# A change to a kernel

A Trainium2 kernel in Tile for eight cores. Each change is traced through the code before it is run; then its result is given, and at the end why.

## The inputs

From the reference program:

~~~python
kernel_name = 'mk_early_fusion_d1_tok_img512_r4_9b5503'
~~~

The reference program's inputs, by name, type and shape, before any split over the cores:

~~~text
x: bfloat16 [16, 3, 224, 224]
txt: bfloat16 [16, 128, 128]
L0_tok_W_main: bfloat16 [64, 768]
L0_tok_b_main: bfloat16 [64]
L0_tok_W_sx: bfloat16 [16, 768]
L0_tok_b_sx: bfloat16 [16]
L0_tok_W_sy: bfloat16 [16, 768]
L0_tok_b_sy: bfloat16 [16]
L0_tok_ln_g: bfloat16 [128]
L0_tok_ln_b: bfloat16 [128]
L0_attn_Wq: bfloat16 [128, 128]
L0_attn_Wk: bfloat16 [128, 128]
L0_attn_Wv: bfloat16 [128, 128]
L0_attn_gn_weight: bfloat16 [128]
L0_attn_gn_bias: bfloat16 [128]
L0_ffn_gate_w: bfloat16 [8, 128]
L0_ffn_w1: bfloat16 [8, 512, 128]
L0_ffn_w2: bfloat16 [8, 128, 512]
L0_ffn_w3: bfloat16 [8, 512, 128]
L0_ffn_sw1: bfloat16 [512, 128]
L0_ffn_sw2: bfloat16 [128, 512]
~~~

## The kernel

This version passes the check below.

~~~python
import numpy as np
import concourse.bass as bass
import concourse.tile as tile
from concourse import mybir
from concourse.libnrt import (
    PhysicalAddress,
    get_dma_mask_from_physical,
    logical_to_physical_core_id,
)
DT = mybir.dt
F32, F32R, BF16, FP16 = DT.float32, DT.float32r, DT.bfloat16, DT.float16
ACTF = mybir.ActivationFunctionType
ALU = mybir.AluOpType
AX = mybir.AxisListType
EPS = 1e-5
S = 324
NI = 196
CK = [(0, 98), (98, 98), (196, 128)]
CAP = 192
HC = 96
NSLOT = 8 * CAP
GROUP = [list(range(8))]
_ALL8 = ("core_a", "core_b", "hbm")
def input_shard_spec():
    return {
        "x": (_ALL8, None, None, None),
        "txt": (_ALL8, None, None),
        "L0_ffn_w1": (_ALL8, None, None),
        "L0_ffn_w2": (_ALL8, None, None),
        "L0_ffn_w3": (_ALL8, None, None),
    }
def _tables():
    D = 128
    sv = (np.arange(0, D, 2, dtype=np.float64) + 0.4 * D) / (1.4 * D)
    sc = sv[None] ** (np.arange(S)[:, None] / 512.0)
    fr = 1.0 / 10000.0 ** (np.arange(64) / 64.0)
    ang = np.arange(S)[:, None] * fr[None]
    sin = np.repeat(np.sin(ang) * sc, 2, -1)
    cos = np.repeat(np.cos(ang) * sc, 2, -1)
    sin[:, 0::2] *= -1.0
    dec = np.broadcast_to(0.9 ** np.arange(S)[None, :], (128, S))
    p = np.arange(128)
    gavg = (p[:, None] // 16 == p[None, :] // 16) / 16.0
    ident = np.eye(128)
    vdec = np.stack([0.9 ** -(float(s0) + p) for s0, _ in CK], 1)
    phi = ((p % 64 < 48) & (p % 16 >= 8)).astype(float)[:, None]
    plo = ((p % 64 < 48) & (p % 16 < 8)).astype(float)[:, None]
    even = ((p // 16) % 2 == 0).astype(float)[:, None]
    prow = np.stack([p + float(HC) * k for k in range(16)], 1)
    valid = np.stack([(p < CK[j % 3][1]).astype(float) for j in range(6)], 1)
    a1 = np.concatenate([phi, plo, even, 1 - even, prow, valid, vdec, ident - 1.0 / 128, ident - gavg, gavg, ident], 1).astype(np.float32)
    a2 = np.concatenate([cos.T, sin.T, dec], 1).astype(np.float32)
    cmask = (p[:, None] <= p[None, :]).astype(float)
    bdiag = (p[:, None] // 16 == p[None, :] // 16).astype(float)
    lstrict = (p[:, None] < p[None, :]).astype(float)
    b = np.concatenate([cmask, bdiag, lstrict], 1).astype(np.float32)
    iota = np.broadcast_to(np.arange(NSLOT)[None, :], (128, NSLOT)).astype(np.float16)
    return a1, a2, b, iota, np.eye(128).astype(np.float16)
def kernel(tc, ins, outs):
    import ml_dtypes
    nc = tc.nc
    out = outs[0]
    ta1, ta2, tb, tiota, tid16 = _tables()
    d_a1 = nc.inline_tensor(ta1, name="tab_a1")
    d_a2 = nc.inline_tensor(ta2, name="tab_a2")
    d_b = nc.inline_tensor(tb.astype(ml_dtypes.bfloat16), name="tab_b")
    d_idb = nc.inline_tensor(np.eye(128).astype(ml_dtypes.bfloat16), name="tab_idb")
    d_iota = nc.inline_tensor(tiota, name="tab_iota")
    d_id16 = nc.inline_tensor(tid16, name="tab_id16")
    from contextlib import ExitStack
    with ExitStack() as st:
        P = st.enter_context(tc.tile_pool(name="p", bufs=1))
        W2 = st.enter_context(tc.tile_pool(name="w2", bufs=2))
        R = st.enter_context(tc.tile_pool(name="r", bufs=6, space=bass.MemoryType.PSUM))
        FP = st.enter_context(tc.tile_pool(name="fp", bufs=1, space=bass.MemoryType.PSUM))
        est = ExitStack()
        E = est.enter_context(tc.tile_pool(name="e", bufs=1))
        def bank(dtype=F32, n=512):
            return R.tile([128, n], dtype, name="bk", tag="bk")
        nc.scalar.preload_act_table_set("natural_log_exp_and_others")
        X = E.tile([128, 14, 224], BF16, name="X")
        WN = E.tile([96, 4, 16, 16], BF16, name="WN")
        IDB_ = P.tile([128, 128], BF16, name="IDB")
        IDB = IDB_[:]
        A1 = P.tile([128, ta1.shape[1]], F32, name="A1")
        A2 = P.tile([128, 3, S], F32, name="A2")
        B_ = P.tile([128, 384], BF16, name="B_")
        txt = P.tile([128, 2, 128], BF16, name="txt")
        nc.vector.memset(WN[:, 3, :, :], 0.0)
        def loadx(eng, b, c):
            eng.dma_start(X[64 * b + 16 * c : 64 * b + 16 * c + 16, :, :], ins["x"][b, c].rearrange("(n p) w -> p n w", p=16))
        nc.sync.dma_start(IDB_[:], d_idb[:, :])
        nc.scalar.dma_start(WN[0:64, 0:3], ins["L0_tok_W_main"][:, :].rearrange("o (c p q) -> o c p q", c=3, p=16))
        nc.scalar.dma_start(WN[64:80, 0:3], ins["L0_tok_W_sx"][:, :].rearrange("o (c p q) -> o c p q", c=3, p=16))
        wsy = ins["L0_tok_W_sy"][:, :].rearrange("o (c p q) -> o c p q", c=3, p=16)
        for k in range(2):
            nc.scalar.dma_start(WN[80:96, 0:3, 8 * k : 8 * k + 8], wsy[:, :, 8 - 8 * k : 16 - 8 * k])
        nc.sync.dma_start(A1[:], d_a1[:, :])
        for c in range(3):
            loadx(nc.sync, 0, c)
        nc.gpsimd.dma_start(txt[:], ins["txt"][:, :, :].rearrange("b t d -> t b d"))
        for c in range(3):
            loadx(nc.gpsimd if c else nc.scalar, 1, c)
        nc.sync.dma_start(A2[:], d_a2[:, :].rearrange("p (a s) -> p a s", a=3))
        rows5 = E.tile([5, 128], BF16, name="rows5")
        for name, row, lo, hi in [
            ("L0_tok_b_main", 0, 0, 64),
            ("L0_tok_b_sx", 0, 64, 80),
            ("L0_tok_b_sx", 0, 80, 96),
            ("L0_tok_b_sy", 0, 96, 112),
            ("L0_tok_b_sy", 0, 112, 128),
            ("L0_tok_ln_g", 1, 0, 128),
            ("L0_tok_ln_b", 2, 0, 128),
            ("L0_attn_gn_weight", 3, 0, 128),
            ("L0_attn_gn_bias", 4, 0, 128),
        ]:
            nc.sync.dma_start(rows5[row : row + 1, lo:hi], ins[name][:].rearrange("(o p) -> o p", o=1))
        qkv = P.tile([128, 3, 128], BF16, name="qkv")
        for i, nm in ((1, "L0_attn_Wk"), (0, "L0_attn_Wq"), (2, "L0_attn_Wv")):
            nc.gpsimd.dma_start(qkv[:, i, :], ins[nm][:, :])
        nc.sync.dma_start(B_[:], d_b[:, :])
        w1n = E.tile([128, 4, 128], BF16, name="w1n")
        w3n = E.tile([128, 4, 128], BF16, name="w3n")
        w2n = E.tile([128, 512], BF16, name="w2n")
        nc.gpsimd.dma_start(w1n[:], ins["L0_ffn_w1"][0].rearrange("(c p) d -> p c d", p=128))
        nc.gpsimd.dma_start(w3n[:], ins["L0_ffn_w3"][0].rearrange("(c p) d -> p c d", p=128))
        nc.gpsimd.dma_start(w2n[:], ins["L0_ffn_w2"][0])
        gw = P.tile([8, 128], BF16, name="gw")
        nc.sync.dma_start(gw[:], ins["L0_ffn_gate_w"][:, :])
        s1n = E.tile([128, 4, 128], BF16, name="s1n")
        s2n = E.tile([128, 512], BF16, name="s2n")
        nc.sync.dma_start(s1n[:], ins["L0_ffn_sw1"][:, :].rearrange("(c p) d -> p c d", p=128))
        nc.sync.dma_start(s2n[:], ins["L0_ffn_sw2"][:, :])
        iota = P.tile([128, NSLOT], FP16, name="iota")
        nc.sync.dma_start(iota[:], d_iota[:, :])
        id16 = P.tile([128, 128], FP16, name="id16")
        nc.sync.dma_start(id16[:], d_id16[:, :])
        PHI, PLO, EVEN, ODD = (A1[:, i : i + 1] for i in range(4))
        PROW = A1[:, 4:20]
        VALID = A1[:, 20:26]
        VDEC = A1[:, 26:29]
        CEN, CGR, GAVG, ID32 = (A1[:, 29 + 128 * i : 29 + 128 * i + 128] for i in range(4))
        CMASK, BDIAG, LSTR = (B_[:, 128 * i : 128 * i + 128] for i in range(3))
        onesr = P.tile([128, 128], F32R, name="onesr")
        ones32 = P.tile([128, 128], F32, name="ones32")
        nc.vector.memset(ones32[:], 1.0 / 128.0)
        nc.vector.tensor_copy(onesr[:], ones32[:])
        onesb = P.tile([128, 128], BF16, name="onesb")
        nc.vector.memset(onesb[:], 1.0)
        epsc = P.tile([128, 1], F32, name="epsc")
        nc.vector.memset(epsc[:], EPS)
        U = E.tile([128, 16, 128], BF16, name="U")
        XS = E.tile([128, 16, 32], BF16, name="XS")
        YS = E.tile([128, 32, 32], BF16, name="YS")
        nc.vector.memset(U[:, :, 64:96], 0.0)
        nc.vector.memset(XS[:], 0.0)
        nc.vector.memset(YS[:], 0.0)
        VX = P.tile([128, 6, 288], F32, name="VX")
        nc.gpsimd.memset(VX[:].rearrange("p a b -> p (a b)"), 0.0)
        class Stream:
            pass
        def mkstream(name, n, nb, b0, s0, chunks):
            s = Stream()
            s.name, s.n, s.nb, s.b0, s.s0, s.chunks = name, n, nb, b0, s0, chunks
            for t, dt in (("HT", F32), ("XH", BF16), ("XL", BF16), ("KN", F32), ("Q", F32), ("QE", F32), ("QO", F32)):
                setattr(s, t, P.tile([128, n], dt, name=f"{t}_{name}"))
            return s
        ST = mkstream("t", 256, 2, 0, NI, [(0, 128, 0, 2), (128, 128, 1, 2)])
        SI = [mkstream(f"i{b}", NI, 1, b, 0, [(0, 98, b, 0), (98, 98, b, 1)]) for b in range(2)]
        def rows(s, name, dtype=F32, k=1):
            nm = f"{name}_{'t' if s is ST else 'i'}"
            return W2.tile([128, k * s.n], dtype, name=nm, tag=nm, bufs=1 if s is ST else 2)
        def rstd(dst, var):
            nc.scalar.activation(dst, var, ACTF.Ln, bias=epsc[:])
            nc.scalar.activation(dst, dst, ACTF.Exp, scale=-0.5)
        def var_rstd(s, sq, avg):
            vp = bank()
            nc.tensor.matmul(vp[:, 0 : s.n], avg, sq[:], start=True, stop=True)
            rs = rows(s, "rs")
            rstd(rs[:], vp[:, 0 : s.n])
            return rs
        def front(s, src, bc):
            n = s.n
            cp = bank()
            nc.tensor.matmul(cp[:, 0:n], CEN, src, start=True, stop=True)
            sq = rows(s, "sq", F32R)
            if bc is None:
                nc.scalar.activation(sq[:], cp[:, 0:n], ACTF.Square)
            else:
                nc.scalar.activation(sq[:], cp[:, 0:n], ACTF.Square, bias=bc)
            yield
            rs = var_rstd(s, sq, onesr[:])
            x = rows(s, "x")
            if bc is None:
                nc.vector.tensor_tensor(x[:], cp[:, 0:n], rs[:], ALU.mult)
            else:
                nc.vector.scalar_tensor_tensor(x[:], cp[:, 0:n], bc, rs[:], ALU.add, ALU.mult)
            nc.vector.tensor_copy(s.XH[:], x[:])
            nc.gpsimd.tensor_tensor(s.XL[:], x[:], s.XH[:], ALU.subtract)
            yield
            pk, pq, pv = bank(), bank(), bank()
            for pp, i in ((pk, 1), (pq, 0)):
                for a, w in enumerate((qkv[:, i, :], qkvs[:, i, :])):
                    for xx in (s.XH, s.XL):
                        nc.tensor.matmul(pp[:, a * n : a * n + n], w, xx[:], start=(xx is s.XH), stop=(xx is s.XL), skip_group_check=True)
            for k, (c0, m, b, ci) in enumerate(s.chunks):
                for xx in (s.XH, s.XL):
                    nc.tensor.matmul(pv[0:m, 128 * k : 128 * k + 128], xx[:, c0 : c0 + m], qkv[:, 2, :], start=(xx is s.XH), stop=(xx is s.XL), skip_group_check=True)
            cs = A2[:, 0:2, s.s0 : s.s0 + n // s.nb]
            if s.nb == 2:
                cs = cs.unsqueeze(2).to_broadcast([128, 2, 2, 128])
            def split(ap):
                if s.nb == 2:
                    return ap.rearrange("p (a b t) -> p a b t", a=2, b=2)
                return ap.rearrange("p (a t) -> p a t", a=2)
            abk = rows(s, "abk", k=2)
            nc.vector.tensor_tensor(split(abk[:]), split(pk[:, 0 : 2 * n]), cs, ALU.mult)
            abq = rows(s, "abq", k=2)
            nc.vector.tensor_tensor(split(abq[:]), split(pq[:, 0 : 2 * n]), cs, ALU.mult)
            s.R = rows(s, "r")
            nc.gpsimd.tensor_tensor(s.R[:], abq[:, 0:n], abq[:, n : 2 * n], ALU.add)
            yield
            kc = bank()
            nc.tensor.matmul(kc[:, 0:n], CGR, abk[:, 0:n], start=True, stop=False)
            nc.tensor.matmul(kc[:, 0:n], CGR, abk[:, n : 2 * n], start=False, stop=True)
            ksq = rows(s, "sq", F32R)
            nc.scalar.activation(ksq[:], kc[:, 0:n], ACTF.Square)
            yield
            krs = var_rstd(s, ksq, gavr[:])
            nc.vector.scalar_tensor_tensor(s.KN[:], kc[:, 0:n], bias32[:, 3:4], krs[:], ALU.mult, ALU.mult)
            nc.gpsimd.tensor_scalar(s.KN[:], s.KN[:], 1.0, bias32[:, 4:5], ALU.mult, ALU.add)
            for k, (c0, m, b, ci) in enumerate(s.chunks):
                vt = VX[0:m, 3 * b + ci, :].rearrange("p (r x) -> p r x", r=2)[:, :, 0:128].rearrange("p r (g h) -> p r g h", g=4)[:, :, :, 0:16]
                nc.scalar.activation(vt, pv[0:m, 128 * k : 128 * k + 128].rearrange("p (g r h) -> p r g h", g=4, r=2), ACTF.Copy, scale=VDEC[0:m, ci : ci + 1])
            yield
        def query(s):
            q = rows(s, "qs")
            nc.scalar.activation(q[:], s.R[:], ACTF.Silu)
            dec = A2[:, 2, s.s0 : s.s0 + s.n // s.nb]
            if s.nb == 2:
                nc.vector.tensor_tensor(s.Q[:].rearrange("p (b t) -> p b t", b=2), q[:].rearrange("p (b t) -> p b t", b=2), dec.unsqueeze(1).to_broadcast([128, 2, 128]), ALU.mult)
            else:
                nc.vector.tensor_tensor(s.Q[:], q[:], dec, ALU.mult)
            nc.gpsimd.tensor_scalar(s.QE[:], s.Q[:], EVEN, 1.0, ALU.mult, ALU.mult)
            nc.gpsimd.tensor_scalar(s.QO[:], s.Q[:], ODD, 1.0, ALU.mult, ALU.mult)
        ops = [FP.tile([128, 512], F32, name=f"op{b}", tag=f"fp{b}") for b in range(2)]
        zb = P.tile([128, 128], BF16, name="zb")
        nc.vector.memset(zb[:], 0.0)
        zx = P.tile([1, 384], BF16, name="zx")
        nc.vector.memset(zx[:], 0.0)
        def clear(ap, n):
            nc.tensor.matmul(ap[:, 0:n], zb[0:1, :], zx[:, 0:n], start=True, stop=False, skip_group_check=True)
        def residual(s, c0, m, b, ci):
            s0 = CK[ci][0]
            for xx in (s.XH, s.XL):
                nc.tensor.matmul(ops[b][:, s0 : s0 + m], IDB, xx[:, c0 : c0 + m], start=False, stop=False, skip_group_check=True)
        def scores(s):
            nm = f"sc_{'t' if s is ST else 'i'}"
            m = s.chunks[0][1]
            sc = W2.tile([128, 4, 4, m], F32, name=nm, tag=nm, bufs=1 if s is ST else 2)
            sps = [bank() for _ in range(4)]
            for k, (c0, _, _, _) in enumerate(s.chunks):
                for par, qq in enumerate((s.QE, s.QO)):
                    o = (2 * k + par) * m
                    for g in range(4):
                        nc.tensor.matmul(
                            sps[g][0:m, o : o + m], s.KN[32 * g : 32 * g + 32, c0 : c0 + m], qq[32 * g : 32 * g + 32, c0 : c0 + m],
                            start=True, stop=True, skip_group_check=True,
                        )
            for g in range(4):
                nc.vector.tensor_tensor(
                    sc[0:m, g, :, :],
                    sps[g][0:m, 0 : 4 * m].rearrange("p (k s) -> p k s", k=4),
                    CMASK[0:m, 0:m].unsqueeze(1).to_broadcast([m, 4, m]),
                    ALU.mult,
                )
            return sc
        def attend(sc, k, m, b, ci, last):
            s0 = CK[ci][0]
            for par in range(2):
                for g in range(4):
                    nc.tensor.matmul(
                        ops[b][32 * g : 32 * g + 32, s0 : s0 + m],
                        VX[0:m, 3 * b + ci, 128 * par + 32 * g : 128 * par + 32 * g + 32],
                        sc[0:m, g, 2 * k + par, :],
                        start=False, stop=(last and par == 1), skip_group_check=True,
                    )
        def states(b):
            s = SI[b]
            ktp = bank()
            for k in range(2):
                nc.tensor.transpose(ktp[0:98, 128 * k : 128 * k + 128], s.KN[:, 98 * k : 98 * k + 98], ID32)
            kt = rows(s, "kt", k=2)
            nc.scalar.copy(kt[0:98, 0:256], ktp[0:98, 0:256])
            stp = bank()
            def vfull(ci):
                return VX[0:98, 3 * b + ci, :].rearrange("p (r x) -> p r x", r=2)[:, :, 0:128].rearrange("p r (g h) -> p g r h", g=4)[:, :, :, 0:16]
            for k in range(2):
                for j in range(k + 1):
                    nc.tensor.matmul(stp[:, 128 * k : 128 * k + 128], kt[0:98, 128 * j : 128 * j + 128], vfull(j), start=(j == 0), stop=(j == k))
            ss = W2.tile([128, 2, 128], F32, name="ss", tag="ss")
            nc.vector.tensor_tensor(ss[:], stp[:, 0:256].rearrange("p (k d) -> p k d", k=2), BDIAG.unsqueeze(1).to_broadcast([128, 2, 128]), ALU.mult)
            return ss
        def cross(ss, s, c0, m, b, ci):
            s0 = CK[ci][0]
            for g in range(4):
                nc.tensor.matmul(
                    ops[b][32 * g : 32 * g + 32, s0 : s0 + m],
                    ss[:, ci - 1, 32 * g : 32 * g + 32],
                    s.Q[:, c0 : c0 + m],
                    start=False, stop=True, skip_group_check=True,
                )
        for b in range(2):
            tp = bank()
            nc.tensor.matmul(tp[:, 0:128], txt[:, b, :], IDB, start=True, stop=True)
            nc.scalar.copy(ST.HT[:, 128 * b : 128 * b + 128], tp[:, 0:128])
        WQ = E.tile([96, 16, 2, 64], BF16, name="WQ")
        wsrc = WN[:].rearrange("o c p q -> o q (c p)")
        for dup in range(2):
            nc.vector.tensor_copy(WQ[:, 0:8, dup, :], wsrc[:, 0:8, :])
            nc.scalar.copy(WQ[:, 8:16, dup, :], wsrc[:, 8:16, :])
        qkvs = P.tile([128, 2, 128], BF16, name="qkvs")
        for i in (1, 0):
            nc.gpsimd.tensor_copy(qkvs[:, i, 0::2], qkv[:, i, 1::2])
            nc.gpsimd.tensor_copy(qkvs[:, i, 1::2], qkv[:, i, 0::2])
        gavr = P.tile([128, 128], F32R, name="gavr")
        nc.gpsimd.tensor_copy(gavr[:], GAVG)
        tft = front(ST, ST.HT[:], None)
        next(tft)
        for k in range(2):
            tp = bank(BF16, 1024)
            tv = tp[:, 0:768].rearrange("p (q o) -> p q o", q=8)
            for i in range(8):
                nc.tensor.transpose(tv[:, i, :], WQ[:, 8 * k + i, :, :].rearrange("o a b -> o (a b)"), IDB_[0:96, 0:96])
            sx, sy = tv[:, :, 64:80], tv[:, :, 80:96]
            q0 = 8 * k
            nc.vector.tensor_copy(U[:, q0 : q0 + 8, 0:64], tv[:, :, 0:64])
            if k == 0:
                nc.vector.tensor_copy(U[:, 8:16, 64:80], sx)
                nc.scalar.copy(XS[:, 8:16, 16:32], sx)
            else:
                nc.vector.tensor_copy(U[:, 0:8, 80:96], sx)
                nc.scalar.copy(XS[:, 0:8, 0:16], sx)
            nc.vector.tensor_scalar(U[:, q0 : q0 + 8, 96:112], sy, PHI, None, ALU.mult)
            nc.vector.tensor_scalar(U[:, q0 : q0 + 8, 112:128], sy, PLO, None, ALU.mult)
            nc.scalar.activation(YS[:, q0 : q0 + 8, 0:16], sy, ACTF.Copy, scale=PLO)
            nc.scalar.activation(YS[:, 16 + q0 : 24 + q0, 16:32], sy, ACTF.Copy, scale=PHI)
        bias32 = P.tile([128, 8], F32, name="bias32")
        next(tft)
        tk = [bank(), bank()]
        def win(b, nh0, nh1, nw0, nw1, q):
            return X[64 * b : 64 * b + 48, nh0:nh1, 16 * nw0 + q : 16 * (nw1 - 1) + q + 1 : 16]
        def tko(b, lo, hi, nh0, nh1, nw0, nw1):
            return tk[b][lo:hi, 0:NI].rearrange("p (n w) -> p n w", n=14)[:, nh0:nh1, nw0:nw1]
        def tokenize(q):
            for b in range(2):
                nc.tensor.matmul(tko(b, 0, 128, 0, 14, 0, 14), U[64 * b : 64 * b + 48, q, :], win(b, 0, 14, 0, 14, q), start=(q == 0), stop=False, skip_group_check=True)
            last = q == 15
            for b in range(2):
                pr = slice(64 * b, 64 * b + 48)
                if q < 8:
                    nc.tensor.matmul(tko(b, 64, 96, 0, 14, 0, 13), XS[pr, q, :], win(b, 0, 14, 1, 14, q), start=False, stop=False, skip_group_check=True)
                else:
                    nc.tensor.matmul(tko(b, 64, 96, 0, 14, 1, 14), XS[pr, q, :], win(b, 0, 14, 0, 13, q), start=False, stop=last, skip_group_check=True)
                nc.tensor.matmul(tko(b, 96, 128, 0, 13, 0, 14), YS[pr, q, :], win(b, 1, 14, 0, 14, q), start=False, stop=False, skip_group_check=True)
                nc.tensor.matmul(tko(b, 96, 128, 1, 14, 0, 14), YS[pr, 16 + q, :], win(b, 0, 13, 0, 14, q), start=False, stop=last, skip_group_check=True)
        for q in range(8):
            tokenize(q)
        tp = bank()
        nc.tensor.matmul(tp[:, 0:5], rows5[:], IDB_[0:5, 0:5], start=True, stop=True)
        nc.vector.tensor_copy(bias32[:, 0:5], tp[:, 0:5])
        tp = bank()
        nc.tensor.matmul(tp[:, 0:1], CEN, bias32[:, 2:3], start=True, stop=True)
        nc.vector.tensor_copy(bias32[:, 5:6], tp[:, 0:1])
        next(tft)
        for q in range(8, 16):
            tokenize(q)
        next(tft)
        wmine = E.tile([128, 1536], BF16, name="wmine")
        for g, wsb in enumerate([w1n[:].rearrange("p c d -> p (c d)"), w3n[:].rearrange("p c d -> p (c d)"), w2n[:]]):
            tp = bank(BF16, 1024)
            for c in range(4):
                nc.tensor.transpose(tp[:, 128 * c : 128 * c + 128], wsb[:, 128 * c : 128 * c + 128], IDB)
            nc.scalar.copy(wmine[:, 512 * g : 512 * g + 512], tp[:, 0:512])
        WE = P.tile([128, 8, 1536], BF16, name="WE")
        with tc.collective(replica_groups=GROUP, shared_outs=[WE[:]], sems=1) as cc:
            inc = cc.remote_dma_broadcast_einops(WE[:], wmine[:], remote_sem=cc.sems[0], repeat="R p f -> S p R f")
            cc.wait_inc(cc.sems[0], inc, acquire=[WE[:]])
        z = [None, None]
        def tokln(s):
            b = s.b0
            t = rows(s, "t")
            nc.vector.tensor_scalar(t[:], tk[b][:, 0:NI], bias32[:, 0:1], None, ALU.add)
            cp = bank()
            nc.tensor.matmul(cp[:, 0:NI], CEN, t[:], start=True, stop=True)
            sq = rows(s, "sq", F32R)
            nc.scalar.activation(sq[:], cp[:, 0:NI], ACTF.Square)
            yield
            rs = var_rstd(s, sq, onesr[:])
            z[b] = rows(s, "z")
            nc.vector.scalar_tensor_tensor(z[b][:], cp[:, 0:NI], bias32[:, 1:2], rs[:], ALU.mult, ALU.mult)
            nc.gpsimd.tensor_scalar(s.HT[:], z[b][:], 1.0, bias32[:, 2:3], ALU.mult, ALU.add)
            yield
        g0, g1 = tokln(SI[0]), tokln(SI[1])
        next(g0)
        next(g1)
        next(tft)
        next(g0)
        next(g1)
        sw1T = P.tile([128, 512], BF16, name="sw1T")
        sw2T = P.tile([128, 512], BF16, name="sw2T")
        for dst, wsb in ((sw1T, s1n[:].rearrange("p c d -> p (c d)")), (sw2T, s2n[:])):
            tp = bank(BF16, 1024)
            for c in range(4):
                nc.tensor.transpose(tp[:, 128 * c : 128 * c + 128], wsb[:, 128 * c : 128 * c + 128], IDB)
            nc.scalar.copy(dst[:], tp[:, 0:512])
        est.close()
        L = st.enter_context(tc.tile_pool(name="l", bufs=1, reuse_waits="tile"))
        f0 = front(SI[0], z[0][:], bias32[:, 5:6])
        f1 = front(SI[1], z[1][:], bias32[:, 5:6])
        for _ in range(3):
            next(f0)
            next(f1)
        for _ in range(2):
            next(f0)
            next(f1)
        for s in (SI[0], SI[1], ST):
            query(s)
        nc.scalar.preload_act_table_set("natural_log_exp_and_others")
        gsum = P.tile([8, 1], F32, name="gsum")
        gc = P.tile([8, 128], F32, name="gc")
        gT = P.tile([128, 8], F32, name="gT")
        nc.vector.tensor_reduce(gsum[:], gw[:], AX.X, ALU.add)
        nc.vector.tensor_scalar(gsum[:], gsum[:], 1.0 / 128.0, None, ALU.mult)
        nc.vector.tensor_scalar(gc[:], gw[:], gsum[:], None, ALU.subtract)
        tp = bank()
        nc.tensor.transpose(tp[:, 0:8], gc[:], ID32[0:8, 0:8])
        nc.vector.tensor_copy(gT[:], tp[:, 0:8])
        H2 = [P.tile([128, S], F32, name=f"H2_{b}") for b in range(2)]
        X2 = P.tile([128, 2, S], BF16, name="X2")
        sc_t = [None, None]
        for b in range(2):
            s = SI[b]
            clear(ops[b], S)
            for ch in s.chunks:
                residual(s, *ch)
            residual(ST, *ST.chunks[b])
        sst = [None, None]
        for b in range(2):
            sst[b] = states(b)
        for b in range(2):
            s = SI[b]
            sc = scores(s)
            attend(sc, 0, 98, b, 0, True)
            cross(sst[b], s, *s.chunks[1])
            attend(sc, 1, 98, b, 1, True)
            nc.vector.scalar_tensor_tensor(H2[b][:, 0:NI], ops[b][:, 0:NI], 0.0, s.HT[:], ALU.max, ALU.add)
        sct = scores(ST)
        for b in range(2):
            cross(sst[b], ST, *ST.chunks[b])
            attend(sct, b, 128, b, 2, True)
            nc.vector.scalar_tensor_tensor(H2[b][:, NI:S], ops[b][:, NI:S], 0.0, ST.HT[:, 128 * b : 128 * b + 128], ALU.max, ALU.add)
        lg = bank()
        x2r = P.tile([128, 6, 128], BF16, name="x2r")
        for b in range(2):
            for ci, (s0, n) in enumerate(CK):
                j = 3 * b + ci
                nc.tensor.matmul(lg[:, 8 * j : 8 * j + 8], H2[b][:, s0 : s0 + 128], gT[:], start=True, stop=True)
        def ln2(b):
            cp = bank()
            nc.tensor.matmul(cp[:, 0:S], CEN, H2[b][:], start=True, stop=True)
            sq = W2.tile([128, S], F32R, name="sq2", tag="sq2")
            nc.scalar.activation(sq[:], cp[:, 0:S], ACTF.Square)
            vp = bank()
            nc.tensor.matmul(vp[:, 0:S], onesr[:], sq[:], start=True, stop=True)
            rs = W2.tile([128, S], F32, name="rs2", tag="rs2")
            rstd(rs[:], vp[:, 0:S])
            nc.vector.tensor_tensor(X2[:, b, :], cp[:, 0:S], rs[:], ALU.mult)
            xp = bank(BF16, 1024)
            for ci, (s0, n) in enumerate(CK):
                nc.tensor.transpose(xp[:, 128 * ci : 128 * ci + 128], X2[:, b, s0 : s0 + 128], IDB)
            nc.scalar.copy(x2r[:, 3 * b : 3 * b + 3, :], xp[:, 0:384].rearrange("p (a d) -> p a d", a=3))
        for b in range(2):
            ln2(b)
        lgv = lg[:, 0:48].rearrange("p (j e) -> p j e", e=8)
        def small(name, shape, dtype=F32):
            return P.tile(shape, dtype, name=name)
        mx = small("mx", [128, 6])
        nc.vector.tensor_reduce(mx[:], lgv, AX.X, ALU.max)
        oh = small("oh", [128, 6, 8])
        nc.vector.tensor_tensor(oh[:], lgv, mx[:].unsqueeze(2).to_broadcast([128, 6, 8]), ALU.is_ge)
        pri = small("pri", [128, 8])
        for e in range(8):
            nc.vector.memset(pri[:, e : e + 1], float(8 - e))
        nc.vector.tensor_tensor(oh[:], oh[:], pri[:].unsqueeze(1).to_broadcast([128, 6, 8]), ALU.mult)
        nc.vector.tensor_reduce(mx[:], oh[:], AX.X, ALU.max)
        nc.vector.tensor_tensor(mx[:], mx[:], VALID, ALU.mult)
        ohb = small("ohb", [128, 6, 8], BF16)
        nc.vector.tensor_tensor(ohb[:], pri[:].unsqueeze(1).to_broadcast([128, 6, 8]), mx[:].unsqueeze(2).to_broadcast([128, 6, 8]), ALU.is_equal)
        rk = bank()
        nc.tensor.matmul(rk[:, 0:48], LSTR, ohb[:].rearrange("p j e -> p (j e)"), start=True, stop=False)
        for j in range(5):
            nc.tensor.matmul(
                rk[:, 8 * (j + 1) : 48].rearrange("p (j e) -> p j e", e=8),
                onesb[:],
                ohb[:, j : j + 1, :].to_broadcast([128, 5 - j, 8]),
                start=False,
                stop=(j == 4),
            )
        rkv = rk[:, 0:48].rearrange("p (j e) -> p j e", e=8)
        ok = small("ok", [128, 6, 8])
        nc.vector.scalar_tensor_tensor(ok[:], rkv, float(CAP), ohb[:], ALU.is_lt, ALU.mult)
        base = small("base", [128, 8])
        for e in range(8):
            nc.vector.memset(base[:, e : e + 1], float(e * CAP + 1))
        sl = small("sl", [128, 6, 8])
        nc.vector.tensor_tensor(sl[:], rkv, base[:].unsqueeze(1).to_broadcast([128, 6, 8]), ALU.add)
        nc.vector.tensor_tensor(sl[:], sl[:], ok[:], ALU.mult)
        slot = small("slot", [128, 6])
        nc.vector.tensor_reduce(slot[:], sl[:], AX.X, ALU.add)
        nc.vector.tensor_scalar(slot[:], slot[:], -1.0, None, ALU.add)
        xs = L.tile([128, NSLOT], BF16, name="xs")
        PM = [L.tile([128, NSLOT], FP16, name=f"PM{j}") for j in range(6)]
        x2h = P.tile([128, 6, 128], FP16, name="x2h")
        nc.gpsimd.tensor_copy(x2h[:], x2r[:])
        for j in range(6):
            nc.vector.tensor_scalar(PM[j][:], iota[:], slot[:, j : j + 1], None, ALU.is_equal)
        for m in range(3):
            gp = bank()
            for j in range(6):
                nc.tensor.matmul(gp[:], x2r[:, j, :], PM[j][:, 512 * m : 512 * m + 512], start=(j == 0), stop=(j == 5))
            nc.scalar.copy(xs[:, 512 * m : 512 * m + 512], gp[:])
        slb = P.tile([128, 6, 128], FP16, name="slb")
        nc.vector.tensor_copy(slb[:], slot[:].unsqueeze(2).to_broadcast([128, 6, 128]))
        srow = P.tile([96, 2, S], FP16, name="srow")
        for b in range(2):
            rp = bank()
            for ci, (s0, n) in enumerate(CK):
                nc.tensor.matmul(rp[0:96, s0 : s0 + n], slb[0:n, 3 * b + ci, 0:96], id16[0:n, 0:n], start=True, stop=True)
            nc.scalar.copy(srow[:, b, :], rp[0:96, 0:S])
        PT = L.tile([96, 16, 2 * S], FP16, name="PT")
        gt = L.tile([128, 4, 2 * S], BF16, name="gt")
        for c in range(4):
            for b in range(2):
                gp = bank()
                nc.tensor.matmul(gp[:, 0:S], sw1T[:, 128 * c : 128 * c + 128], X2[:, b, :], start=True, stop=True)
                nc.scalar.activation(gt[:, c, S * b : S * b + S], gp[:, 0:S], ACTF.Gelu)
        fpt = [FP.tile([128, 512], F32, name=f"fq{b}", tag=f"fp{b}") for b in range(2)]
        fp = [fpt[b][0:108, 0:384].rearrange("p (j d) -> p j d", j=3) for b in range(2)]
        for b in range(2):
            clear(fpt[b], 384)
        recv = P.tile([108, 8, 2, 384], BF16, name="recv")
        nc.gpsimd.memset(recv[:].rearrange("p a b c -> p (a b c)").bitcast(F32), 0.0)
        for b in range(2):
            for j in range(3):
                nc.tensor.matmul(fp[b][:, j, :], H2[b][:, j::3], ID32, start=False, stop=False, skip_group_check=True)
                for c in range(4):
                    nc.tensor.matmul(fp[b][:, j, :], gt[:, c, S * b + j : S * b + S : 3], sw2T[:, 128 * c : 128 * c + 128], start=False, stop=False, skip_group_check=True)
        ys = P.tile([96, 16, 128], BF16, name="ys")
        def scatter(e):
            for b in range(2):
                for j in range(3):
                    for kk in (2 * e, 2 * e + 1):
                        nc.tensor.matmul(fp[b][:, j, :], PT[:, kk, S * b + j : S * b + S : 3], ys[:, kk, :], start=False, stop=(kk == 15), skip_group_check=True)
        for e in range(8):
            hT = W2.tile([128, 4, CAP], BF16, name="hT", tag="hT")
            xe = xs[:, CAP * e : CAP * e + CAP]
            for hf in range(2):
                p1, p3 = bank(), bank()
                for i in range(2):
                    c = 2 * hf + i
                    nc.tensor.matmul(p1[:, CAP * i : CAP * i + CAP], WE[:, e, 128 * c : 128 * c + 128], xe, start=True, stop=True)
                for i in range(2):
                    c = 2 * hf + i
                    nc.tensor.matmul(p3[:, CAP * i : CAP * i + CAP], WE[:, e, 512 + 128 * c : 512 + 128 * c + 128], xe, start=True, stop=True)
                sg = W2.tile([128, 2 * CAP], BF16, name="sg", tag="sg")
                nc.scalar.activation(sg[:], p1[:, 0 : 2 * CAP], ACTF.Silu)
                nc.vector.tensor_tensor(hT[:, 2 * hf : 2 * hf + 2, :].rearrange("p a s -> p (a s)"), p3[:, 0 : 2 * CAP], sg[:], ALU.mult)
            yp = bank()
            for hf in range(2):
                for c in range(4):
                    nc.tensor.matmul(yp[0:96, 128 * hf : 128 * hf + 128], hT[:, c, HC * hf : HC * hf + HC], WE[:, e, 1024 + 128 * c : 1024 + 128 * c + 128], start=(c == 0), stop=(c == 3))
            nc.scalar.copy(ys[:, 2 * e : 2 * e + 2, :], yp[0:96, 0:256].rearrange("p (a d) -> p a d", a=2))
            for hf in range(2):
                nc.vector.tensor_scalar(PT[:, 2 * e + hf, :], srow[:].rearrange("p b s -> p (b s)"), PROW[0:96, 2 * e + hf : 2 * e + hf + 1], None, ALU.is_equal)
            if e:
                scatter(e - 1)
        fin = [P.tile([108, 3, 128], BF16, name=f"fin{b}") for b in range(2)]
        scatter(7)
        for b in range(2):
            nc.scalar.copy(fin[b][:], fp[b])
        ov = out[:, :, :].rearrange("(r b) (p j) d -> p r b (j d)", b=2, j=3)
        for b in range(2):
            nc.sync.dma_start(ov[:, 0, b, :], fin[b][:].rearrange("p j d -> p (j d)"))
        with tc.collective(replica_groups=GROUP, shared_outs=[recv[:]], sems=2) as cc:
            for arm in tc.SwitchCoreId([mybir.EngineType.Pool]):
                r = arm.logical % 8
                base_l = arm.logical - r
                phys = [logical_to_physical_core_id(base_l + i, arm.node_id_4, trn_type="TRN2") for i in range(8)]
                pa = PhysicalAddress.from_phys(phys[0], node_id=arm.node_id_4)
                if r:
                    m = get_dma_mask_from_physical(arm.pa.phys, phys[0])
                    for b in range(2):
                        cc.remote_dma(recv[:, r, b, :], fin[b][:].rearrange("p j d -> p (j d)"), remote_sem=cc.sems[b], pid=pa.pnc, routing_id=pa.rid, dma_engine_mask=m)
                else:
                    cc.wait_entry_barrier(synchronizes=[recv[:]])
                    tot = sum(bin(get_dma_mask_from_physical(phys[i], phys[0])).count("1") for i in range(1, 8))
                    for b in range(2):
                        cc.wait_inc(cc.sems[b], tot, acquire=[recv[:, :, b, :]])
        for b in range(2):
            nc.sync.dma_start(ov[:, 1:8, b, :], recv[:, 1:8, b, :])
~~~

## The check

Each version is built for the chip and then run in the instruction-level simulator with its race detector on. The run must end, and the outputs must be finite and agree with the reference within bounds. A version can fail by a data race, a semaphore race, a deadlock, NaN or inf, wrong values, a read of memory that it has not written, or a refusal by the build. The simulator fills memory that was never written with NaN and refuses most reads of bytes that still belong to an earlier tile. Tile gives a tile its slot at its first write; tiles of one tag take their slots in the order in which the code first writes them, while other ready work may be reordered; a deadlock over slots is found when the kernel is built.

## Change 1, to the kernel above

~~~diff
--- before.py
+++ after.py
@@ -17,7 +17,7 @@
 NI = 196
 CK = [(0, 98), (98, 98), (196, 128)]
 CAP = 192
-HC = 96
+NCK = (8 * CAP) // 128
 NSLOT = 8 * CAP
 GROUP = [list(range(8))]
 _ALL8 = ("core_a", "core_b", "hbm")
@@ -46,7 +46,7 @@
     phi = ((p % 64 < 48) & (p % 16 >= 8)).astype(float)[:, None]
     plo = ((p % 64 < 48) & (p % 16 < 8)).astype(float)[:, None]
     even = ((p // 16) % 2 == 0).astype(float)[:, None]
-    prow = np.stack([p + float(HC) * k for k in range(16)], 1)
+    prow = np.stack([p + 128.0 * k for k in range(16)], 1)
     valid = np.stack([(p < CK[j % 3][1]).astype(float) for j in range(6)], 1)
     a1 = np.concatenate([phi, plo, even, 1 - even, prow, valid, vdec, ident - 1.0 / 128, ident - gavg, gavg, ident], 1).astype(np.float32)
     a2 = np.concatenate([cos.T, sin.T, dec], 1).astype(np.float32)
@@ -68,6 +68,7 @@
     d_iota = nc.inline_tensor(tiota, name="tab_iota")
     d_id16 = nc.inline_tensor(tid16, name="tab_id16")
     from contextlib import ExitStack
+    from itertools import zip_longest
     with ExitStack() as st:
         P = st.enter_context(tc.tile_pool(name="p", bufs=1))
         W2 = st.enter_context(tc.tile_pool(name="w2", bufs=2))
@@ -77,7 +78,7 @@
         E = est.enter_context(tc.tile_pool(name="e", bufs=1))
         def bank(dtype=F32, n=512):
             return R.tile([128, n], dtype, name="bk", tag="bk")
-        nc.scalar.preload_act_table_set("natural_log_exp_and_others")
+        st.enter_context(tc.manual_schedule(engines={mybir.EngineType.Activation}))
         X = E.tile([128, 14, 224], BF16, name="X")
         WN = E.tile([96, 4, 16, 16], BF16, name="WN")
         IDB_ = P.tile([128, 128], BF16, name="IDB")
@@ -89,12 +90,13 @@
         nc.vector.memset(WN[:, 3, :, :], 0.0)
         def loadx(eng, b, c):
             eng.dma_start(X[64 * b + 16 * c : 64 * b + 16 * c + 16, :, :], ins["x"][b, c].rearrange("(n p) w -> p n w", p=16))
-        nc.sync.dma_start(IDB_[:], d_idb[:, :])
-        nc.scalar.dma_start(WN[0:64, 0:3], ins["L0_tok_W_main"][:, :].rearrange("o (c p q) -> o c p q", c=3, p=16))
+        nc.sync.dma_start(WN[0:64, 0:3], ins["L0_tok_W_main"][:, :].rearrange("o (c p q) -> o c p q", c=3, p=16))
         nc.scalar.dma_start(WN[64:80, 0:3], ins["L0_tok_W_sx"][:, :].rearrange("o (c p q) -> o c p q", c=3, p=16))
         wsy = ins["L0_tok_W_sy"][:, :].rearrange("o (c p q) -> o c p q", c=3, p=16)
         for k in range(2):
             nc.scalar.dma_start(WN[80:96, 0:3, 8 * k : 8 * k + 8], wsy[:, :, 8 - 8 * k : 16 - 8 * k])
+        nc.scalar.preload_act_table_set("natural_log_exp_and_others")
+        nc.sync.dma_start(IDB_[:], d_idb[:, :])
         nc.sync.dma_start(A1[:], d_a1[:, :])
         for c in range(3):
             loadx(nc.sync, 0, c)
@@ -141,6 +143,11 @@
         VDEC = A1[:, 26:29]
         CEN, CGR, GAVG, ID32 = (A1[:, 29 + 128 * i : 29 + 128 * i + 128] for i in range(4))
         CMASK, BDIAG, LSTR = (B_[:, 128 * i : 128 * i + 128] for i in range(3))
+        zw = P.tile([128, 512], BF16, name="zw")
+        nc.vector.memset(zw[:], 0.0)
+        warm = bank()
+        for _ in range(14):
+            nc.tensor.matmul(warm[:], zw[:, 0:128], zw[:], start=True, stop=True)
         onesr = P.tile([128, 128], F32R, name="onesr")
         ones32 = P.tile([128, 128], F32, name="ones32")
         nc.vector.memset(ones32[:], 1.0 / 128.0)
@@ -219,6 +226,9 @@
             nc.vector.tensor_tensor(split(abq[:]), split(pq[:, 0 : 2 * n]), cs, ALU.mult)
             s.R = rows(s, "r")
             nc.gpsimd.tensor_tensor(s.R[:], abq[:, 0:n], abq[:, n : 2 * n], ALU.add)
+            for k, (c0, m, b, ci) in enumerate(s.chunks):
+                vt = VX[0:m, 3 * b + ci, :].rearrange("p (r x) -> p r x", r=2)[:, :, 0:128].rearrange("p r (g h) -> p r g h", g=4)[:, :, :, 0:16]
+                nc.scalar.activation(vt, pv[0:m, 128 * k : 128 * k + 128].rearrange("p (g r h) -> p r g h", g=4, r=2), ACTF.Copy, scale=VDEC[0:m, ci : ci + 1])
             yield
             kc = bank()
             nc.tensor.matmul(kc[:, 0:n], CGR, abk[:, 0:n], start=True, stop=False)
@@ -229,9 +239,6 @@
             krs = var_rstd(s, ksq, gavr[:])
             nc.vector.scalar_tensor_tensor(s.KN[:], kc[:, 0:n], bias32[:, 3:4], krs[:], ALU.mult, ALU.mult)
             nc.gpsimd.tensor_scalar(s.KN[:], s.KN[:], 1.0, bias32[:, 4:5], ALU.mult, ALU.add)
-            for k, (c0, m, b, ci) in enumerate(s.chunks):
-                vt = VX[0:m, 3 * b + ci, :].rearrange("p (r x) -> p r x", r=2)[:, :, 0:128].rearrange("p r (g h) -> p r g h", g=4)[:, :, :, 0:16]
-                nc.scalar.activation(vt, pv[0:m, 128 * k : 128 * k + 128].rearrange("p (g r h) -> p r g h", g=4, r=2), ACTF.Copy, scale=VDEC[0:m, ci : ci + 1])
             yield
         def query(s):
             q = rows(s, "qs")
@@ -244,12 +251,8 @@
             nc.gpsimd.tensor_scalar(s.QE[:], s.Q[:], EVEN, 1.0, ALU.mult, ALU.mult)
             nc.gpsimd.tensor_scalar(s.QO[:], s.Q[:], ODD, 1.0, ALU.mult, ALU.mult)
         ops = [FP.tile([128, 512], F32, name=f"op{b}", tag=f"fp{b}") for b in range(2)]
-        zb = P.tile([128, 128], BF16, name="zb")
-        nc.vector.memset(zb[:], 0.0)
-        zx = P.tile([1, 384], BF16, name="zx")
-        nc.vector.memset(zx[:], 0.0)
         def clear(ap, n):
-            nc.tensor.matmul(ap[:, 0:n], zb[0:1, :], zx[:, 0:n], start=True, stop=False, skip_group_check=True)
+            nc.tensor.matmul(ap[:, 0:n], zw[0:1, 0:128], zw[0:1, 0:n], start=True, stop=False, skip_group_check=True)
         def residual(s, c0, m, b, ci):
             s0 = CK[ci][0]
             for xx in (s.XH, s.XL):
@@ -325,8 +328,6 @@
             nc.gpsimd.tensor_copy(qkvs[:, i, 1::2], qkv[:, i, 0::2])
         gavr = P.tile([128, 128], F32R, name="gavr")
         nc.gpsimd.tensor_copy(gavr[:], GAVG)
-        tft = front(ST, ST.HT[:], None)
-        next(tft)
         for k in range(2):
             tp = bank(BF16, 1024)
             tv = tp[:, 0:768].rearrange("p (q o) -> p q o", q=8)
@@ -346,15 +347,25 @@
             nc.scalar.activation(YS[:, q0 : q0 + 8, 0:16], sy, ACTF.Copy, scale=PLO)
             nc.scalar.activation(YS[:, 16 + q0 : 24 + q0, 16:32], sy, ACTF.Copy, scale=PHI)
         bias32 = P.tile([128, 8], F32, name="bias32")
-        next(tft)
+        tp = bank()
+        nc.tensor.matmul(tp[:, 0:5], rows5[:], IDB_[0:5, 0:5], start=True, stop=True)
+        nc.vector.tensor_copy(bias32[:, 0:5], tp[:, 0:5])
+        tp = bank()
+        nc.tensor.matmul(tp[:, 0:1], CEN, bias32[:, 2:3], start=True, stop=True)
+        nc.vector.tensor_copy(bias32[:, 5:6], tp[:, 0:1])
+        for _ in front(ST, ST.HT[:], None):
+            pass
+        query(ST)
+        nc.scalar.preload_act_table_set("natural_log_exp_and_others")
         tk = [bank(), bank()]
         def win(b, nh0, nh1, nw0, nw1, q):
             return X[64 * b : 64 * b + 48, nh0:nh1, 16 * nw0 + q : 16 * (nw1 - 1) + q + 1 : 16]
         def tko(b, lo, hi, nh0, nh1, nw0, nw1):
             return tk[b][lo:hi, 0:NI].rearrange("p (n w) -> p n w", n=14)[:, nh0:nh1, nw0:nw1]
-        def tokenize(q):
+        for q in range(16):
             for b in range(2):
                 nc.tensor.matmul(tko(b, 0, 128, 0, 14, 0, 14), U[64 * b : 64 * b + 48, q, :], win(b, 0, 14, 0, 14, q), start=(q == 0), stop=False, skip_group_check=True)
+        for q in range(16):
             last = q == 15
             for b in range(2):
                 pr = slice(64 * b, 64 * b + 48)
@@ -364,24 +375,12 @@
                     nc.tensor.matmul(tko(b, 64, 96, 0, 14, 1, 14), XS[pr, q, :], win(b, 0, 14, 0, 13, q), start=False, stop=last, skip_group_check=True)
                 nc.tensor.matmul(tko(b, 96, 128, 0, 13, 0, 14), YS[pr, q, :], win(b, 1, 14, 0, 14, q), start=False, stop=False, skip_group_check=True)
                 nc.tensor.matmul(tko(b, 96, 128, 1, 14, 0, 14), YS[pr, 16 + q, :], win(b, 0, 13, 0, 14, q), start=False, stop=last, skip_group_check=True)
-        for q in range(8):
-            tokenize(q)
-        tp = bank()
-        nc.tensor.matmul(tp[:, 0:5], rows5[:], IDB_[0:5, 0:5], start=True, stop=True)
-        nc.vector.tensor_copy(bias32[:, 0:5], tp[:, 0:5])
-        tp = bank()
-        nc.tensor.matmul(tp[:, 0:1], CEN, bias32[:, 2:3], start=True, stop=True)
-        nc.vector.tensor_copy(bias32[:, 5:6], tp[:, 0:1])
-        next(tft)
-        for q in range(8, 16):
-            tokenize(q)
-        next(tft)
         wmine = E.tile([128, 1536], BF16, name="wmine")
         for g, wsb in enumerate([w1n[:].rearrange("p c d -> p (c d)"), w3n[:].rearrange("p c d -> p (c d)"), w2n[:]]):
             tp = bank(BF16, 1024)
             for c in range(4):
                 nc.tensor.transpose(tp[:, 128 * c : 128 * c + 128], wsb[:, 128 * c : 128 * c + 128], IDB)
-            nc.scalar.copy(wmine[:, 512 * g : 512 * g + 512], tp[:, 0:512])
+            nc.vector.tensor_copy(wmine[:, 512 * g : 512 * g + 512], tp[:, 0:512])
         WE = P.tile([128, 8, 1536], BF16, name="WE")
         with tc.collective(replica_groups=GROUP, shared_outs=[WE[:]], sems=1) as cc:
             inc = cc.remote_dma_broadcast_einops(WE[:], wmine[:], remote_sem=cc.sems[0], repeat="R p f -> S p R f")
@@ -404,7 +403,6 @@
         g0, g1 = tokln(SI[0]), tokln(SI[1])
         next(g0)
         next(g1)
-        next(tft)
         next(g0)
         next(g1)
         sw1T = P.tile([128, 512], BF16, name="sw1T")
@@ -413,7 +411,7 @@
             tp = bank(BF16, 1024)
             for c in range(4):
                 nc.tensor.transpose(tp[:, 128 * c : 128 * c + 128], wsb[:, 128 * c : 128 * c + 128], IDB)
-            nc.scalar.copy(dst[:], tp[:, 0:512])
+            nc.vector.tensor_copy(dst[:], tp[:, 0:512])
         est.close()
         L = st.enter_context(tc.tile_pool(name="l", bufs=1, reuse_waits="tile"))
         f0 = front(SI[0], z[0][:], bias32[:, 5:6])
@@ -424,7 +422,7 @@
         for _ in range(2):
             next(f0)
             next(f1)
-        for s in (SI[0], SI[1], ST):
+        for s in SI:
             query(s)
         nc.scalar.preload_act_table_set("natural_log_exp_and_others")
         gsum = P.tile([8, 1], F32, name="gsum")
@@ -471,17 +469,19 @@
             nc.tensor.matmul(cp[:, 0:S], CEN, H2[b][:], start=True, stop=True)
             sq = W2.tile([128, S], F32R, name="sq2", tag="sq2")
             nc.scalar.activation(sq[:], cp[:, 0:S], ACTF.Square)
+            yield
             vp = bank()
             nc.tensor.matmul(vp[:, 0:S], onesr[:], sq[:], start=True, stop=True)
             rs = W2.tile([128, S], F32, name="rs2", tag="rs2")
             rstd(rs[:], vp[:, 0:S])
             nc.vector.tensor_tensor(X2[:, b, :], cp[:, 0:S], rs[:], ALU.mult)
+            yield
             xp = bank(BF16, 1024)
             for ci, (s0, n) in enumerate(CK):
                 nc.tensor.transpose(xp[:, 128 * ci : 128 * ci + 128], X2[:, b, s0 : s0 + 128], IDB)
             nc.scalar.copy(x2r[:, 3 * b : 3 * b + 3, :], xp[:, 0:384].rearrange("p (a d) -> p a d", a=3))
-        for b in range(2):
-            ln2(b)
+        for _ in zip_longest(ln2(0), ln2(1)):
+            pass
         lgv = lg[:, 0:48].rearrange("p (j e) -> p j e", e=8)
         def small(name, shape, dtype=F32):
             return P.tile(shape, dtype, name=name)
@@ -532,38 +532,32 @@
             nc.scalar.copy(xs[:, 512 * m : 512 * m + 512], gp[:])
         slb = P.tile([128, 6, 128], FP16, name="slb")
         nc.vector.tensor_copy(slb[:], slot[:].unsqueeze(2).to_broadcast([128, 6, 128]))
-        srow = P.tile([96, 2, S], FP16, name="srow")
+        srow = P.tile([128, 2, S], FP16, name="srow")
         for b in range(2):
             rp = bank()
             for ci, (s0, n) in enumerate(CK):
-                nc.tensor.matmul(rp[0:96, s0 : s0 + n], slb[0:n, 3 * b + ci, 0:96], id16[0:n, 0:n], start=True, stop=True)
-            nc.scalar.copy(srow[:, b, :], rp[0:96, 0:S])
-        PT = L.tile([96, 16, 2 * S], FP16, name="PT")
+                nc.tensor.matmul(rp[:, s0 : s0 + n], slb[0:n, 3 * b + ci, :], id16[0:n, 0:n], start=True, stop=True)
+            nc.scalar.copy(srow[:, b, :], rp[:, 0:S])
+        PT = L.tile([128, NCK, 2 * S], FP16, name="PT")
+        for kk in range(NCK):
+            nc.vector.tensor_scalar(PT[:, kk, :], srow[:].rearrange("p b s -> p (b s)"), PROW[:, kk : kk + 1], None, ALU.is_equal)
         gt = L.tile([128, 4, 2 * S], BF16, name="gt")
         for c in range(4):
             for b in range(2):
                 gp = bank()
                 nc.tensor.matmul(gp[:, 0:S], sw1T[:, 128 * c : 128 * c + 128], X2[:, b, :], start=True, stop=True)
                 nc.scalar.activation(gt[:, c, S * b : S * b + S], gp[:, 0:S], ACTF.Gelu)
-        fpt = [FP.tile([128, 512], F32, name=f"fq{b}", tag=f"fp{b}") for b in range(2)]
-        fp = [fpt[b][0:108, 0:384].rearrange("p (j d) -> p j d", j=3) for b in range(2)]
-        for b in range(2):
-            clear(fpt[b], 384)
+        fp = [FP.tile([128, 512], F32, name=f"fq{b}", tag=f"fp{b}") for b in range(2)]
         recv = P.tile([108, 8, 2, 384], BF16, name="recv")
         nc.gpsimd.memset(recv[:].rearrange("p a b c -> p (a b c)").bitcast(F32), 0.0)
         for b in range(2):
-            for j in range(3):
-                nc.tensor.matmul(fp[b][:, j, :], H2[b][:, j::3], ID32, start=False, stop=False, skip_group_check=True)
-                for c in range(4):
-                    nc.tensor.matmul(fp[b][:, j, :], gt[:, c, S * b + j : S * b + S : 3], sw2T[:, 128 * c : 128 * c + 128], start=False, stop=False, skip_group_check=True)
-        ys = P.tile([96, 16, 128], BF16, name="ys")
-        def scatter(e):
-            for b in range(2):
-                for j in range(3):
-                    for kk in (2 * e, 2 * e + 1):
-                        nc.tensor.matmul(fp[b][:, j, :], PT[:, kk, S * b + j : S * b + S : 3], ys[:, kk, :], start=False, stop=(kk == 15), skip_group_check=True)
-        for e in range(8):
-            hT = W2.tile([128, 4, CAP], BF16, name="hT", tag="hT")
+            for c in range(4):
+                nc.tensor.matmul(fp[b][:, 0:S], sw2T[:, 128 * c : 128 * c + 128], gt[:, c, S * b : S * b + S], start=(c == 0), stop=False, skip_group_check=True)
+        ys = P.tile([128, NCK, 128], BF16, name="ys")
+        hTs = [None] * 8
+        def expert(e):
+            hT = W2.tile([128, 4, CAP], BF16, name="hT", tag="hT", bufs=4)
+            hTs[e] = hT
             xe = xs[:, CAP * e : CAP * e + CAP]
             for hf in range(2):
                 p1, p3 = bank(), bank()
@@ -576,19 +570,33 @@
                 sg = W2.tile([128, 2 * CAP], BF16, name="sg", tag="sg")
                 nc.scalar.activation(sg[:], p1[:, 0 : 2 * CAP], ACTF.Silu)
                 nc.vector.tensor_tensor(hT[:, 2 * hf : 2 * hf + 2, :].rearrange("p a s -> p (a s)"), p3[:, 0 : 2 * CAP], sg[:], ALU.mult)
+        def down(i):
             yp = bank()
-            for hf in range(2):
+            for k, e, lo, m, po in ((0, 0, 0, 128, 0), (1, 0, 128, 64, 0), (1, 1, 0, 64, 64), (2, 1, 64, 128, 0)):
                 for c in range(4):
-                    nc.tensor.matmul(yp[0:96, 128 * hf : 128 * hf + 128], hT[:, c, HC * hf : HC * hf + HC], WE[:, e, 1024 + 128 * c : 1024 + 128 * c + 128], start=(c == 0), stop=(c == 3))
-            nc.scalar.copy(ys[:, 2 * e : 2 * e + 2, :], yp[0:96, 0:256].rearrange("p (a d) -> p a d", a=2))
-            for hf in range(2):
-                nc.vector.tensor_scalar(PT[:, 2 * e + hf, :], srow[:].rearrange("p b s -> p (b s)"), PROW[0:96, 2 * e + hf : 2 * e + hf + 1], None, ALU.is_equal)
-            if e:
-                scatter(e - 1)
+                    nc.tensor.matmul(yp[po : po + m, 128 * k : 128 * k + 128], hTs[2 * i + e][:, c, lo : lo + m], WE[:, 2 * i + e, 1024 + 128 * c : 1024 + 128 * c + 128], start=(c == 0), stop=(c == 3), skip_group_check=True)
+            nc.scalar.copy(ys[:, 3 * i : 3 * i + 3, :], yp[:, 0:384].rearrange("p (a d) -> p a d", a=3))
+        def scatter(i):
+            for kk in range(3 * i, 3 * i + 3):
+                for b in range(2):
+                    nc.tensor.matmul(fp[b][:, 0:S], ys[:, kk, :], PT[:, kk, S * b : S * b + S], start=False, stop=(kk == NCK - 1), skip_group_check=True)
+        for i in range(4):
+            expert(2 * i)
+            if i:
+                down(i - 1)
+            expert(2 * i + 1)
+            if i:
+                scatter(i - 1)
+        down(3)
+        scatter(3)
         fin = [P.tile([108, 3, 128], BF16, name=f"fin{b}") for b in range(2)]
-        scatter(7)
-        for b in range(2):
-            nc.scalar.copy(fin[b][:], fp[b])
+        for b in range(2):
+            oT = W2.tile([128, S], BF16, name="oT", tag="oT")
+            nc.vector.tensor_tensor(oT[:], fp[b][:, 0:S], H2[b][:], ALU.add)
+            tp = bank(BF16, 1024)
+            for j in range(3):
+                nc.tensor.transpose(tp[0:108, 128 * j : 128 * j + 128], oT[:, j::3], IDB)
+            nc.scalar.copy(fin[b][:].rearrange("p j d -> p (j d)"), tp[0:108, 0:384])
         ov = out[:, :, :].rearrange("(r b) (p j) d -> p r b (j d)", b=2, j=3)
         for b in range(2):
             nc.sync.dma_start(ov[:, 0, b, :], fin[b][:].rearrange("p j d -> p (j d)"))
~~~

### Trace

1. The diff, hunk by hunk:
 - `HC` goes, `NCK` = 12 arrives, and `prow` steps by 128.
 - `manual_schedule` covers Activation. The first table preload moves after three scalar DMAs. `WN[0:64]` and `IDB_` loads are reordered on sync.
 - `zw` [128,512] replaces `zb`/`zx`. A `warm` bank takes 14 matmuls.
 - In `front`, the VX writes move from stage 5 to stage 3.
 - `bias32`, all of ST's front and `query(ST)` move before `tk`. Tokenize splits into two loops.
 - `wmine`, `sw1T` and `sw2T` evacuate on vector.
 - `ln2` becomes an interleaved generator.
 - `srow`, `PT` and `ys` become 128 partitions, `PT` and `ys` by 12 chunks. `fp` holds the transposed output. `hT` gets 4 slots. `down`/`scatter` run per expert pair, and `oT` with transposes makes `fin`.

2. Names. `HC` was read by `prow`, the old `yp` matmul and nothing else, and both are rewritten. `zb`/`zx` were read only in `clear`. `clear` now uses `zw[0:1, 0:128]` and `zw[0:1, 0:n]` with n = 324, inside 512, and `zw` is memset before use. `tft` has no remaining `next`.

3. Warm bank: is it harmful that nobody reads it? All 14 matmuls are start and stop, on one engine, into a whole [128,512] F32 bank. `zw` is written beforehand. The tile's last access is the fourteenth matmul, so its slot returns.

4. Does ST's front find its inputs? `bias32[:, 3:4]` and `[:, 4:5]` come from the `rows5` matmul, now printed above the loop. `gavr` and `qkvs` are written by gpsimd before it. `A2`, `qkv`, `VDEC` arrive by DMAs issued earlier, and Tile orders them. VX is zeroed by `nc.gpsimd.memset(VX...)` before the moved `nc.scalar.activation(vt, ...)`, and `pv` is written in the same stage. The five yields are exhausted by the `for`. For images, 3 + 2 `next` calls reach the fifth yield, after `KN`.

5. Does in-order Activation create a cycle over slots? Live `bk` tiles in code order, with 6 slots:
 - Front of ST alone: `pk, pq, pv` = 3, then `kc` + `vp` = 2.
 - Tokenize and `wmine`: `tk` 2 plus one transpose bank = 3.
 - `tokln`: `tk` 2, then `cp0`, `cp1`, at most 4; then `cp0`, `cp1`, `vp`.
 - Image fronts: stage 3 takes three, all read in that stage (`pv` now included), then the other three. Before, `pv` stayed held to stage 5.
 - `scores`: 4.
 - `ln2` pair: `lg, cp0, cp1, vp0`, then `vp1`; later `lg` + `xp` tiles. At most 5.
 - Expert: `p1, p3` = 2; `down`: 1.
 Never above 6. Since first writes of the tag follow code order and Activation does too, the earliest unfinished instruction always has its slot.

6. Other tags. `hT`, bufs=4: `expert(0)`, `expert(1)`, `expert(2)` make 3 live; `down(0)` frees 0 and 1; `expert(3)`, then `expert(4)` with 2 and 3 live. At i=3, `expert(6)` sees 4, 5 live, `down(2)` frees them, `expert(7)` follows. Peak 3. `sq2`/`rs2` have two slots for the two interleaved b. ST's `sq_t`, `rs_t` have one slot each, each user reading before the next writes. `fp0`/`fp1`: `fq` waits for the last `H2` read of `op`, which precedes it.

7. Tokenize split. For each b, `start=(q == 0)` is on the first full matmul, covering partitions 0–127 and 196 columns. All bits are set there, so the XS and YS parts add. Each bank `tk[b]` is fed only from rows 64b to 64b+47, so two row tiles do not meet in one bank. Only the summation order changes.

8. Slot geometry. For i = 0: k=0 is expert 0 slots 0–127; k=1 is expert 0 slots 128–191 on partitions 0–63 and expert 1 slots 0–63 (global 192–255) on partitions 64–127; k=2 is expert 1 slots 64–191 (global 256–383). Chunk kk row p is global 128·kk + p, matching `PROW` = p + 128k. For i = 3, chunks 9–11 end at 1535. `ys[:, 3*i : 3*i + 3]` fills 12 chunks. `hT` slices end at 192 = CAP.

9. Does a `start=True` in `down` spoil a neighbour? The Trainium skill's PSUM page says `first_mm` clears bits over the bank and written quadrants, not data. Order is k0 (4 matmuls), k1 low half, k1 high half, k2, so every earlier group is complete when the next starts. Could k1's start slip between k0's c=1 and c=2? Two TensorE accesses to one bank in a tile keep queue order. The two k1 halves use column positions 0 and 64 with 64 rows out, in different quadrants, legal starts. All of `yp[:, 0:384]` is written before the scalar copy.

10. PT. `srow` is now 128 rows, from `slb[0:n, ..., :]`, with values -1..1535, exact in fp16. `PT` is [128,12,648], all 12 written before `scatter`. A dropped token has -1 and matches no row. Row 128 of nothing is touched.

11. `fp` transposed. The shared FFN uses `sw2T` [hidden, d] as stationary and `gt` [hidden, token] as moving, giving [d, 324], with `start=(c == 0)` covering the same 324 columns that everything later adds to. `scatter` uses `ys` [slot, d] and `PT` [slot, token], the same layout and columns. bf16 stationary with fp16 moving is the pair `x2r`/`PM` already uses. Residual: was the H2 matmul lost? `oT = fp + H2[b]` puts it back, one PSUM and one SBUF input on vector. It is rounded once to bf16, as `fin` was.

12. Final transpose. `oT[:, j::3]` has 108 columns, tokens 3p+j, into `tp[0:108, 128j:128j+128]`, bf16 to bf16. The skill's pair-of-slots rule for 2-byte transposes holds: unit step, even run of 128, aligned. The copy reads only written rows 0–107, columns 0–383. `fin` keeps its layout, so the `ov` store and the remote DMAs are unaffected.

13. Space. `hT` +3072 B, `oT` about +1300 B, `ys` -1024 B, `PT` in L -5184 B. No net growth where L is live. PSUM stays 6 + 2 banks.

14. Moved evacuations to vector: `wmine` is read by the broadcast, which Tile orders through the tile. ACT preloads choose tables only; the build places needed loads.

15. Forecast: no fault is met. The riskiest new access is the split chunk in `yp`, closed by the tuple `(1, 0, 128, 64, 0), (1, 1, 0, 64, 64)` agreeing with `PROW`. The remaining risk lies in how `manual_schedule` treats slots and in the build rules unseen. A pass is expected.

Verdict before the run: it passes the check (chance of passing: 83 in 100).

### Result

The version passed the check.

## Why change 1 passed

A near version read memory that it had not written, or went out of bounds:

~~~text
concourse.bass_interp.WorkerFailure: Worker process crashed during simulation: 1 (exit code 1), 2 (exit code 1), 3 (exit code 1), 4 (exit code 1), 5 (exit code 1), 6 (exit code 1), 7 (exit code 1), 8 (exit code 1)
Worker 1 raised RuntimeError: Attempt to read data for sbuf tensor x2r_832 (id: 109) accessed memory that's partially uninitialized
(The other workers' errors are in this exception's `raised`, and on stderr.)
~~~

From that version to this one:

~~~diff
--- before.py
+++ after.py
@@ -69,4 +69,5 @@
     d_id16 = nc.inline_tensor(tid16, name="tab_id16")
     from contextlib import ExitStack
+    from itertools import zip_longest
     with ExitStack() as st:
         P = st.enter_context(tc.tile_pool(name="p", bufs=1))
@@ -480,5 +481,5 @@
                 nc.tensor.transpose(xp[:, 128 * ci : 128 * ci + 128], X2[:, b, s0 : s0 + 128], IDB)
             nc.scalar.copy(x2r[:, 3 * b : 3 * b + 3, :], xp[:, 0:384].rearrange("p (a d) -> p a d", a=3))
-        for _ in zip(ln2(0), ln2(1)):
+        for _ in zip_longest(ln2(0), ln2(1)):
             pass
         lgv = lg[:, 0:48].rearrange("p (j e) -> p j e", e=8)
~~~

The near version broke at the interleaving of `ln2`. It has two `yield`s, so three segments; the third transposes `X2` and writes `x2r[:, 3 * b : 3 * b + 3, :]`. Each generator needs a third resumption, which runs that segment and then ends.

The near version drove them with `zip(ln2(0), ln2(1))`. On the third round `zip` resumes `ln2(0)`, which writes `x2r[:, 0:3]` and ends. `zip` then stops without resuming `ln2(1)`, so the copy into `x2r[:, 3:6]` is never traced. The message fits: worker 1 reports that a read of `x2r_832` "accessed memory that's partially uninitialized". All eight workers crashed, but only worker 1's error is printed. It does not name the reader; likely it is `nc.gpsimd.tensor_copy(x2h[:], x2r[:])`, which reads the whole tile. The `gp` matmuls over `x2r[:, j, :]` for `j` 3 to 5 would also meet unwritten data.

`for _ in zip_longest(ln2(0), ln2(1)):` keeps resuming the longer side, so both third segments are traced and all six blocks of `x2r` are written. In the kernel before the change `ln2` was a plain function, called once per `b`, which wrote both halves.

The deciding rule is Python's own iteration rule applied to the code; the message confirms its effect.

On a chip. No chip run of this version is shown, and a pass in the simulator leaves that open.

The trace in hindsight. No step that bears on the verdict is false. Step 1 says that the `WN[0:64]` and `IDB_` loads are "reordered on sync", but the `WN[0:64]` load was issued from `nc.scalar` before and moves to `nc.sync`. The near version's loop is left unchecked: step 4 runs `front` to its last yield, but `ln2` gets only a bank count in step 5 and a slot count in step 6, and neither asks whether both generators reach the third segment. Step 15 names the split chunk in `yp` as the riskiest access, while the neighbouring failure lay in `x2r`. The recounts stand, among them three `hT` slots at peak, 1296 B for `oT`, and chunks 9–11 ending at slot 1535. Steps 14 and 15 lean on unprinted behaviour of the table preload and `manual_schedule`; the run settles both for the check only.

To carry over. When a change turns a helper into a generator with work after its last `yield`, run the driving loop by hand to its final resumption: `zip` over equal-length generators drops the last segment of every one but the first.
